# A change to a kernel

A Trainium2 kernel in raw Bass. Each change is traced through the code before it is run; then its result is given, and at the end why.

## The inputs

From the reference program:

~~~python
kernel_name = 'mk_gnn_resnorm_d1_gnn_r32_c59dbb'
_drawn_inputs = setup_inputs
def setup_inputs(seed: int=0):
    np.random.seed(seed)
    _w = jnp.asarray
    def _rec_inputs():
        import jax
        import jax.numpy as jnp
        _gk = jax.random.key(seed)
        x = -0.0003713 + 1 * jax.random.normal(jax.random.fold_in(_gk, 1), (3125, 256), jnp.float32)
        src = jax.random.randint(jax.random.fold_in(_gk, 2), (50000,), 0, 3125, jnp.int32)
        dst = jax.random.randint(jax.random.fold_in(_gk, 3), (50000,), 0, 3125, jnp.int32)
        _o = jnp.argsort(dst, stable=True)
        src = src[_o]
        dst = dst[_o]
        edge_type_8 = jax.random.randint(jax.random.fold_in(_gk, 12), (50000,), 0, 8, jnp.int32)
        return (x, src, dst, edge_type_8)
    x, src, dst, edge_type_8 = _rec_inputs()
    def _L0_gnn_setup():
        import jax, jax.numpy as jnp
        import numpy as np
        N, E = (50000, 25000)
        IN = HID = OUT = 256
        K = 3
        def _gcn_norm(edge_index, num_nodes):
            row, col = (edge_index[0], edge_index[1])
            deg = jax.ops.segment_sum(jnp.ones((edge_index.shape[1],), jnp.float32), col, num_segments=num_nodes)
            dis = jnp.where(deg > 0, jax.lax.rsqrt(jnp.maximum(deg, 1.0)), 0.0)
            return dis[row] * dis[col]
        def _tagconv(x, src, dst, norm, W, b):
            out = x @ W[0]
            h = x
            for k in range(1, K + 1):
                msg = norm[:, None] * h[src]
                h = jax.ops.segment_sum(msg, dst, num_segments=x.shape[0])
                out = out + h @ W[k]
            return out + b
        key = jax.random.key(seed)
        ks = jax.random.split(key, 9)
        s = 0.02
        return {'x': jax.random.normal(ks[0], (N, IN), dtype=jnp.float32), 'edge_index': jax.random.randint(ks[1], (2, E), 0, N, dtype=jnp.int32), 'edge_type': jax.random.randint(ks[2], (E,), 0, 8, dtype=jnp.int32), 'W1': jax.random.normal(ks[3], (K + 1, IN, HID), dtype=jnp.float32) * s, 'b1': jnp.zeros((HID,), dtype=jnp.float32), 'W2': jax.random.normal(ks[4], (K + 1, HID, HID), dtype=jnp.float32) * s, 'b2': jnp.zeros((HID,), dtype=jnp.float32), 'W3': jax.random.normal(ks[5], (K + 1, HID, OUT), dtype=jnp.float32) * s, 'b3': jnp.zeros((OUT,), dtype=jnp.float32)}
    _L0_gnn_all = _L0_gnn_setup()
    _L0_gnn_in = {k: v for k, v in _L0_gnn_all.items() if k in ('W1', 'b1', 'W2', 'b2', 'W3', 'b3')}
    del _L0_gnn_all
    return {'x': x, 'src': src, 'dst': dst, 'edge_type_8': edge_type_8, 'L0_gnn_W1': _L0_gnn_in['W1'], 'L0_gnn_b1': _L0_gnn_in['b1'], 'L0_gnn_W2': _L0_gnn_in['W2'], 'L0_gnn_b2': _L0_gnn_in['b2'], 'L0_gnn_W3': _L0_gnn_in['W3'], 'L0_gnn_b3': _L0_gnn_in['b3']}
def setup_inputs(seed=0):
    import zlib
    import numpy as np
    out = dict(_drawn_inputs(seed))
    spreads = {'L0_gnn_b1': (0.0, 0.544), 'L0_gnn_b2': (0.0, 0.1), 'L0_gnn_b3': (0.0, 0.1)}
    factors = {'L0_gnn_W1': 3.608}
    for name, (base, spread) in spreads.items():
        noise = np.random.default_rng([zlib.crc32(name.encode()), seed]).standard_normal(out[name].shape)
        drawn = base * np.exp(spread * noise) if base else spread * noise
        out[name] = jnp.asarray(drawn.astype(out[name].dtype))
    for name, factor in factors.items():
        out[name] = (out[name] * factor).astype(out[name].dtype)
    return out
~~~

## The kernel

This version passes the check below. Parts that the changes do not touch are left out, as marked.

~~~python
from contextlib import ExitStack
import concourse.bass as bass
from concourse import mybir
P = 128
N = 3125
E = 50000
F = 256
NT = 25
NP = NT * P
TAIL = N - (NT - 1) * P
GD = 4
GS = 5
GW = GS * GD
NW = -(-N // GD)
NG = -(-NW // GS)
NQ = 3
QW = 7
JW = QW * P
HP = 125
HN = N // HP
CHUNK = ((0, 2), (2, 4), (4, 7))
KEYS = NT * GD
WIN = 128
GRAN = 16
BV = 8
NB = -(-NW // BV)
NO = 3
CST = 14
WQ, WT, WP = 3, 12, 17
AHEAD = 4
AQ = (0, 1, 2, 3)
AL = (3, 8, 12, 16, 20, 23)
FAR = 10000.0
RB = 4
SC = 2048.0
SV = 16.0
EPS = 1e-5
HALF = 64
XL = 2 * NT + 16
NCH = -(-E // P)
PT = 9
LOW = 2.0 ** -10
HIGH = 60000.0
AMAX = 87.5
NAM = 4 * NT
ALU = mybir.AluOpType
ACT = mybir.ActivationFunctionType
AX = mybir.AxisListType
F32 = mybir.dt.float32
F16 = mybir.dt.float16
F8 = mybir.dt.float8e4
I32 = mybir.dt.int32
I16 = mybir.dt.int16
U8 = mybir.dt.uint8
def rows(t):
    return P if t < NT - 1 else TAIL
def schedule():
    out = [("T", 0, 0), ("T", 0, 1)]
    for t in range(NT):
        if t + 2 < NT:
            out.append(("T", 0, t + 2))
        out.append(("P", 0, 3, t))
    for L in range(3):
        for k in (2, 1, 0):
            for t in range(NT):
                out.append(("P", L, k, t))
                if k == 0 and L < 2:
                    if t >= 1:
                        out.append(("T", L + 1, t - 1))
                    if t >= 2:
                        out.append(("P", L + 1, 3, t - 2))
        if L < 2:
            out.append(("P", L + 1, 3, NT - 2))
            out.append(("T", L + 1, NT - 1))
            out.append(("P", L + 1, 3, NT - 1))
    return out
def general_path(nc, x, edges, Ws, bb, vd, out, A8, bank, cst, dg, w, g, lnb, identf, onesf, S, s_msg):
    line = []
    region = A8[:, :, :].rearrange("p a b -> p (a b)")
    at = [0]
    def take(n, dt=F32):
        v = region[:, at[0]:at[0] + 4 * n].bitcast(dt)
        at[0] += 4 * n
        return v
    gTs = take(2 * NP).rearrange("p (c n) -> p c n", c=2)
    Wf = take(2048).rearrange("p (c k n) -> p c k n", c=2, k=4)
    iot = take(PT * P)
    oh = take(PT * P)
    msg = take(F)
    srcI = take(NCH, I32)
    dstI = take(NCH, I32)
    dstF = take(NCH)
    tmI = take(NCH, I32)
    dhi = take(NCH)
    dlo = take(NCH)
    sm = take(16)
    smi = take(4, I32)
    def op(name, fn, inc=1):
        line.append((name, fn, inc))
    def loop(fns, lp):
        line.append(("loop", fns, lp))
    def opened(e):
        e.sem_inc(S["s_ld"], 1)
        e.sem_inc(S["s_turn"], 1)
    op("sp", opened, 0)
    op("sp", lambda e: e.dma_start(srcI, edges[0, :, :]), 16)
    op("sp", lambda e: e.dma_start(dstI, edges[1, :, :]), 16)
    op("pool", lambda e: e.iota(iot, pattern=[[1, PT * P]], base=0, channel_multiplier=0,
                                allow_small_or_imprecise_dtypes=True))
    op("dve", lambda e: e.tensor_copy(dstF, dstI))
    op("dve", lambda e: e.tensor_scalar(tmI, dstI, 7, None, ALU.logical_shift_right))
    op("dve", lambda e: e.tensor_copy(dhi, tmI))
    op("dve", lambda e: e.tensor_scalar(tmI, dstI, P - 1, None, ALU.bitwise_and))
    op("dve", lambda e: e.tensor_copy(dlo, tmI))
    op("dve", lambda e: e.memset(oh, 0.0))
    DG = bank[7]
    op("pe", lambda e: e.matmul(DG[:, 0:NT], oh[:, 0:P], oh[:, 0:NT], start=True, stop=False, skip_group_check=True))
    loops = [0]
    def deg_dve(e, i, n0):
        e.wait_ge(S["s_ld"], i + n0 + 1)
        e.tensor_scalar(oh[:, 0:P], iot[:, 0:P], dlo[:, bass.ds(i, 1)], None, ALU.is_equal)
        e.tensor_scalar(oh[:, P:P + NT], iot[:, 0:NT], dhi[:, bass.ds(i, 1)], None,
                        ALU.is_equal).then_inc(S["s_lp"], 1)
    def deg_pe(e, i, n0):
        e.wait_ge(S["s_lp"], i + n0 + 1)
        e.matmul(DG[:, 0:NT], oh[:, 0:P], oh[:, P:P + NT], start=False, stop=False,
                 skip_group_check=True).then_inc(S["s_ld"], 1)
    loop({"dve": deg_dve, "pe": deg_pe}, 0)
    op("dve", lambda e: e.tensor_copy(dg[:, 0, :], DG[:, 0:NT]))
    op("dve", lambda e: e.tensor_scalar(dg[:, 1, :], dg[:, 0, :], 1.0, None, ALU.max))
    op("act", lambda e: e.activation(dg[:, 2, :], dg[:, 1, :], ACT.Sqrt))
    op("dve", lambda e: e.reciprocal(dg[:, 3, :], dg[:, 1, :]))
    op("dve", lambda e: e.tensor_scalar(dg[:, 4, :], dg[:, 0, :], 1.0, None, ALU.min))
    op("dve", lambda e: e.tensor_tensor(cst[:, 0, :], dg[:, 3, :], dg[:, 4, :], ALU.mult))
    op("dve", lambda e: e.reciprocal(dg[:, 5, :], dg[:, 2, :]))
    op("dve", lambda e: e.tensor_tensor(dg[:, 6, :], dg[:, 5, :], dg[:, 1, :], ALU.mult))
    op("dve", lambda e: e.tensor_tensor(dg[:, 7, :], dg[:, 6, :], dg[:, 2, :], ALU.add))
    op("dve", lambda e: e.tensor_scalar(cst[:, 2, :], dg[:, 7, :], 0.5, None, ALU.mult))
    op("dve", lambda e: e.reciprocal(cst[:, 3, :], cst[:, 2, :]))
    wt, wu = w[:, 0, :], w[:, 1, :]
    gt, xt = g[:, 0, :], g[:, 1, :]
    def turned(t):
        for c in range(2):
            op("pe", lambda e, c=c: e.transpose(bank[6][:, c * P:(c + 1) * P], gt[:, c * P:(c + 1) * P],
                                                identf[:, :]))
        op("dve", lambda e: e.tensor_copy(gTs[:, :, t * P:(t + 1) * P],
                                          bank[6][:, 0:F].rearrange("p (c m) -> p c m", c=2)))
    def project(L, k, t, acc, first):
        for c in range(2):
            op("pe", lambda e, c=c: e.matmul(acc, gTs[:, c, t * P:(t + 1) * P], Wf[:, c, k, :],
                                             start=(first and c == 0), stop=False, skip_group_check=True))
    def v_out(t, acc, b):
        op("dve", lambda e: e.tensor_scalar(wt, acc, cst[:, 0, t:t + 1], None, ALU.mult))
        op("sp", lambda e: e.dma_start(vd[b][t * P:(t + 1) * P, :], wt), 16)
# ... lines 155 to 175 left out
                def hop_dve(e, i, n0, q=q):
                    e.wait_ge(S["s_ld"], i + n0 + 1)
                    e.tensor_copy(smi[:, 0:1], srcI[:, bass.ds(i, 1)])
                    e.tensor_scalar(sm[:, 0:1], dstF[:, bass.ds(i, 1)], float(-q * PT * P), None,
                                    ALU.add).then_inc(S["s_lp"], 1)
                    e.wait_ge(S["s_lp"], 2 * i + n0 + n0 - NCH + 1)
                    e.tensor_scalar(oh, iot, sm[:, 0:1], None, ALU.is_equal).then_inc(S["s_lp"], 1)
                def hop_pool(e, i, n0, ms=s_msg[loops[0] - 1], src=vd[(k + 1) % 2 if k < 2 else 1]):
                    e.wait_ge(S["s_lp"], 2 * i + n0 + n0 - NCH + 1)
                    e.sem_inc(S["s_pl"], 1)
                    e.indirect_dma_start(msg, None, src[:, :],
                                         bass.IndirectOffsetOnAxis(ap=smi[:, 0:1], axis=0)).then_inc(ms, 16)
                def hop_pe(e, i, n0, ms=s_msg[loops[0] - 1], tiles=tiles, accs=accs):
                    e.wait_ge(S["s_lp"], 2 * i + n0 + n0 - NCH + 2)
                    e.wait_ge(ms, i * 16 + 16)
                    for n, t in enumerate(tiles):
                        mm = e.matmul(accs[t], oh[:, n * P:(n + 1) * P], msg, start=False, stop=False,
                                      skip_group_check=True)
                    mm.then_inc(S["s_ld"], 1)
# ... lines 195 to 246 left out
    return run
def groups_of(t):
    last = [-1] + [min(NG - 1, (P * (i + 1) - 1) // GW) for i in range(NT)]
    return list(range(last[t] + 1, last[t + 1] + 1)) if t < NT else []
def trailing(sched, empty, split):
    out = []
    held = None
    for it in sched:
        if it[0] == "T":
            out.append(it)
            continue
        L, k, t = it[1:]
        if k == 2 and held:
            out.append(held)
            held = None
        if (L, k) == (0, 2):
            gs = [("B", gi) for gi in groups_of(t + 1)]
            before = ("P", 0, 2, t - 1), ("V", 0, 2, t - 1)
            out += (gs[:empty] + ([before[0]] if t else []) + gs[empty:split] + ([before[1]] if t else [])
                    + gs[split:])
            if t == NT - 1:
                out += [it, ("V",) + it[1:]]
            continue
        out.append(it)
        if held:
            out.append(held)
        held = ("V",) + it[1:] if k > 0 else None
        if held and (L, k) != (0, 3):
            out.append(held)
            held = None
    return out
def bass_tag_gnn_layernorm(nc, x, table, heads, edges, Ws, bs, vd, degd, out):
    SCHED = schedule()
    pe_no, v_no, t_no = {}, {}, {}
    for it in SCHED:
        if it[0] == "T":
            t_no[it[1:]] = len(t_no)
        else:
            pe_no[it[1:]] = len(pe_no)
            if it[2] > 0:
                v_no[it[1:]] = len(v_no)
    p_of = {e: key for key, e in pe_no.items()}
    vbuf = {(L, k): (L + 3 - k) % 2 for L in range(3) for k in (3, 2, 1)}
    with ExitStack() as ctx:
        def sb(name, shape, dt):
            return ctx.enter_context(nc.sbuf_tensor(name, shape, dt))
        def ps(name, shape, dt):
            return ctx.enter_context(nc.psum_tensor(name, shape, dt))
        def sem(name):
            return ctx.enter_context(nc.semaphore(name))
        A8 = sb("A8", [P, NT, NP], F8)
        V = [sb(f"V{i}", [P, NT, 512], F16) for i in range(2)]
        AT = sb("AT", [P, NP], F16)
# ... lines 300 to 306 left out
        thS = sb("thS", [P, GD + 1], F32)
        cS = sb("cS", [P, len(AQ), GD + 1], F32)
        cD = sb("cD", [P, len(AQ), GD], F32)
        dgw = sb("dgw", [P, QW, GD], F32)
        dgT = sb("dgT", [NT, P], F32)
# ... lines 312 to 328 left out
        OB = w12[:, 0:NO * P * BV].rearrange("p (r j v) -> p r j v", r=NO, v=BV)
        OK = w12[:, 3072:3072 + NO * KEYS * BV].rearrange("p (r j v) -> p r j v", r=NO, v=BV)
# ... lines 331 to 335 left out
        LT = ([v0[:, i * JW:(i + 1) * JW] for i in range(14)] + [g1[:, i * JW:(i + 1) * JW] for i in range(10)]
              + [AT[:, 0:JW]])
        iotaJ = AT[:, JW:2 * JW]
        G = g1[:, 8960:8960 + 4 * JW].bitcast(I32).rearrange("p (q s e) -> p q s e", q=QW, s=2)
# ... lines 340 to 356 left out
        PB = [bank[bank_of[e]] for e in range(len(p_of))]
        TB = bank[3:5]
        BB = bank[5:7]
        names = ("s_h s_w s_b s_cst s_cnt s_idx s_gat s_wk s_ki s_kt s_kb s_ka s_lt s_la s_hs s_vis s_ev s_ob s_dw s_dr s_dz s_dt s_wq s_wi s_deg s_dg s_sq s_cs "
                 "s_whi s_wp s_x s_ps s_a1 s_d1 s_a2 s_v s_gx s_g s_tp s_th s_tl s_z s_ln s_sd s_o s_dd s_st s_ck s_pk s_flag s_turn s_lp s_ld s_pl s_at s_sg s_dl").split()
        S = {n: sem(n) for n in names}
# ... lines 363 to 369 left out
        def ending(eng, name):
            eng.wait_ge(S["s_flag"], 1)
            bad = eng.value_load(flag[0:1, 0:1], min_val=0, max_val=1)
            with eng.If(bad != 0):
                general(eng, name)
        @block.sync
        def _(sp):
            def store(t):
                sp.wait_ge(S["s_o"], t + 1)
                sp.dma_start(out[t * P:t * P + rows(t), :], g[0:rows(t), t % RB, :]).then_inc(s_ol[t % RB], 16)
# ... lines 380 to 388 left out
            sp.dma_start(degd.rearrange("(q p w) -> p q w", q=QW, w=GD), dgw[:, :, :]).then_inc(S["s_dr"], 16)
            sp.wait_ge(S["s_dr"], 16)
            sp.dma_start(dgT[:, :], degd[0:NP].rearrange("(a b) -> a b", b=P)).then_inc(S["s_dt"], 16)
            for i in range(RB, XL):
                if i < NT + RB:
                    sp.wait_ge(S["s_gx"], i - RB + 1)
                elif i < NT + 16 + RB:
                    sp.wait_ge(S["s_wq"], 3 * (i - RB - NT) + 3)
                else:
                    sp.wait_ge(S["s_z"], i - RB - NT - 16 + 1)
                if NT <= i < NT + 16:
                    L, c, k = 1 + (i - NT) // 8, (i - NT) // 4 % 2, (i - NT) % 4
                    sp.dma_start(xr[:, i % RB, :], Ws[L][k, c * P:(c + 1) * P, :]).then_inc(s_xl[i % RB], 16)
                    continue
                t = i if i < NT else i - NT - 16
                sp.dma_start(xr[0:rows(t), i % RB, :], x[t * P:t * P + rows(t), :]).then_inc(s_xl[i % RB], 16)
                if i - NT - 16 - RB >= 0:
                    store(i - NT - 16 - RB)
            for t in range(NT - RB, NT):
                store(t)
            for i in range(RB):
                sp.wait_ge(s_ol[i], 16 * len(range(i, NT, RB)))
            ending(sp, "sp")
        @block.gpsimd
        def _(pool):
            iota = dict(channel_multiplier=0, allow_small_or_imprecise_dtypes=True)
            pool.memset(ones16[:, 0:1], 1.0).then_inc(S["s_cst"], 1)
            pool.iota(iotaJ, pattern=[[1, JW]], base=0, **iota).then_inc(S["s_cst"], 1)
            pool.memset(ones16[:, 1:2], 0.5).then_inc(S["s_cst"], 1)
            pool.iota(thr[:, 0, :], pattern=[[GD * P, QW]], base=0, channel_multiplier=GD,
                      allow_small_or_imprecise_dtypes=True).then_inc(S["s_cst"], 1)
            pool.wait_ge(S["s_cst"], 4)
            pool.tensor_scalar(thr[:, 1, :], thr[:, 0, :], 1.5, 0.0, ALU.add, ALU.add).then_inc(S["s_cst"], 1)
            pool.iota(thS[:, :], pattern=[[-2, GD + 1]], base=GD, **iota).then_inc(S["s_cst"], 1)
            pool.memset(identf[:, :], 0.0).then_inc(S["s_cst"], 1)
            pool.wait_ge(S["s_cst"], 7)
            pool.affine_select(out=identf[:, :], in_=identf[:, :], compare_op=ALU.not_equal, fill=1.0, base=0,
                               pattern=[[-1, P]], channel_multiplier=1).then_inc(S["s_cst"], 1)
            pool.iota(iotaB, pattern=[[1, P], [0, BV]], base=0, **iota).then_inc(S["s_cst"], 1)
            pool.memset(want[:, 0:1], float(E)).then_inc(S["s_cst"], 1)
            pool.memset(want[:, 1:2], 0.0).then_inc(S["s_cst"], 1)
            pool.memset(want[:, 2:3], 15.0).then_inc(S["s_cst"], 1)
            pool.memset(onesf[:, :], 1.0).then_inc(S["s_cst"], 1)
            pool.memset(A8[:, :, (NG - 1) * GW:NP], 0.0).then_inc(S["s_cst"], 1)
            pool.wait_ge(S["s_idx"], 1)
            for c, (q0, q1) in enumerate(CHUNK):
                for q in range(q0, q1):
                    pool.indirect_dma_start(G[:, q, :, :].rearrange("p s e -> p (s e)"), None, table[:, :],
                                            bass.IndirectOffsetOnAxis(ap=idx[:, q:q + 1], axis=0)).then_inc(s_gl[c], 16)
            pool.wait_ge(S["s_w"], 32)
            hl = Whl[:, 0].rearrange("p c k n -> p (c k) n")
            pool.tensor_scalar(Wsc, Wraw, SV * SC, None, ALU.mult).then_inc(S["s_wp"], 1)
            pool.wait_ge(S["s_whi"], 1)
            pool.wait_ge(S["s_wp"], 1)
            pool.tensor_scalar(Wraw, hl[:, :, 0:F], SC, None, ALU.mult).then_inc(S["s_wp"], 1)
            pool.wait_ge(S["s_wp"], 2)
            pool.tensor_tensor(hl[:, :, F:512], Wsc, Wraw, ALU.subtract).then_inc(S["s_wp"], 1)
            pool.wait_ge(S["s_cs"], 1)
            for t in range(NT):
                pool.wait_ge(s_xl[t % RB], 16 * (t // RB + 1))
                if t >= RB:
                    pool.wait_ge(S["s_tp"], t - RB + 1)
                pool.tensor_scalar(g[:, t % RB, :], xr[:, t % RB, :], cst[:, 2, t:t + 1], 0.0, ALU.mult,
                                   ALU.add).then_inc(S["s_gx"], 1)
            for t in range(NT):
                pool.wait_ge(S["s_ev"], groups_of(t)[-1] + 1)
                src = A8[0:HALF, NT - 1, t * P:(t + 1) * P]
                pool.tensor_copy(AT[0:HALF, t * P:(t + 1) * P], src).then_inc(S["s_at"], 1)
                pool.wait_ge(S["s_at"], 2 * t + 1)
                pool.tensor_scalar(AT[HALF:P, t * P:(t + 1) * P], AT[0:HALF, t * P:(t + 1) * P], 1.0 / SC, 0.0, ALU.mult,
                                   ALU.add).then_inc(S["s_at"], 1)
            for i in range(16):
                L, c, k = 1 + i // 8, i // 4 % 2, i % 4
                raw = xr[:, (NT + i) % RB, :]
                pool.wait_ge(S["s_wi"], i + 1)
                pool.tensor_scalar(raw, raw, SV, 0.0, ALU.mult, ALU.add).then_inc(S["s_wq"], 1)
                pool.wait_ge(S["s_wq"], 3 * i + 1)
                pool.tensor_tensor(raw, raw, Whl[:, L, c, k, 0:F], ALU.subtract).then_inc(S["s_wq"], 1)
                pool.wait_ge(S["s_wq"], 3 * i + 2)
                pool.tensor_scalar(Whl[:, L, c, k, F:512], raw, SC, 0.0, ALU.mult, ALU.add).then_inc(S["s_wq"], 1)
            ending(pool, "pool")
        @block.scalar
        def _(act):
            act.wait_ge(S["s_cst"], 1)
            act.activation(lnb[:, 0, 0:1], ones16[:, 0:1], ACT.Sign)
            act.wait_ge(S["s_cst"], 2)
            act.wait_ge(S["s_hs"], 2)
            for i in AL:
                act.activation(LT[i][0:HP, :], iotaJ[0:HP, :], ACT.Sign, bias=hb[:, i:i + 1]).then_inc(S["s_la"], 1)
            act.wait_ge(S["s_w"], 32)
            act.activation(Whl[:, 0].rearrange("p c k n -> p (c k) n")[:, :, 0:F], Wraw, ACT.Copy,
                           scale=SV).then_inc(S["s_whi"], 1)
            act.wait_ge(S["s_cst"], CST)
            for c, (q0, q1) in enumerate(CHUNK):
                n0, n1 = q0 * P, min(q1 * P, NB * BV)
                act.wait_ge(S["s_dl"], c + 1)
                for q in [q for q in AQ if q0 <= q < q1]:
                    for i in range(GD + 1):
                        n = (q * (GD + 1) + i) * P
                        act.activation(v0[:, n:n + P], gf[:, q * P:(q + 1) * P], ACT.Sign, scale=2.0,
                                       bias=thS[:, i:i + 1], accum_out=cS[:, q, i:i + 1]).then_inc(S["s_sg"], 1)
                act.wait_ge(S["s_kt"], c + 1)
                act.activation(KBb[:, n0:n1], TB[1][:, 0:n1 - n0], ACT.Copy).then_inc(S["s_ka"], 1)
            act.activation(thS[:, 0:2], onesf[:, :], ACT.Sqrt)
            def columns(gi):
                n = min(GS, NW - gi * GS)
                act.wait_ge(S["s_vis"], gi + 1)
                act.activation(A8[:, :, gi * GW:gi * GW + n * GD].rearrange("p a (g w) -> p a g w", w=GD),
                               BB[gi % 2][:, 0:n * KEYS].rearrange("p (g a w) -> p a g w", a=NT, w=GD),
                               ACT.Copy, saturate=False).then_inc(S["s_ev"], 1)
            for gi in groups_of(0):
                columns(gi)
            act.wait_ge(S["s_dg"], 2)
            act.activation(dg[:, 2, :], dg[:, 1, :], ACT.Sqrt).then_inc(S["s_sq"], 1)
            act.wait_ge(S["s_cs"], 1)
            for it in trailing(SCHED, 1, 3):
                if it[0] == "B":
                    columns(it[1])
                    continue
                if it[0] == "T":
                    _, L, t = it
                    j = t_no[(L, t)]
                    act.wait_ge(S["s_tp"], j + 1)
                    act.activation(gT[:, t, :, 0, :], TB[j % 2][:, 0:F].rearrange("p (c m) -> p c m", c=2),
                                   ACT.Copy, scale=1.0 / SC).then_inc(S["s_th"], 1)
                    continue
                what, L, k, t = it
                e = pe_no[(L, k, t)]
                if what == "V":
                    v = v_no[(L, k, t)]
                    act.wait_ge(S["s_d1"], e + 1)
                    r = P if t < NT - 1 else HALF
                    act.activation(V[vbuf[(L, k)]][0:r, t, 0:F], PB[e][0:r, 0:F], ACT.Copy,
                                   scale=1.0 / SC).then_inc(S["s_a2"], 1)
                    if (L, k) == (0, 1) and t < 16:
                        i = NT + t
                        act.wait_ge(s_xl[i % RB], 16 * (i // RB + 1))
                        act.wait_ge(S["s_vis"], NG)
                        act.activation(Whl[:, 1 + t // 8, t // 4 % 2, t % 4, 0:F], xr[:, i % RB, :], ACT.Copy,
                                       scale=SV).then_inc(S["s_wi"], 1)
                    continue
                act.wait_ge(S["s_ps"], e + 1)
                if e >= RB:
                    act.wait_ge(S["s_d1"], e - RB + 1)
                lo = PB[e][:, F:512]
                if k > 0:
                    sc = cst[:, 0, t:t + 1]
                elif L < 2:
                    sc = 1.0 / SV
                else:
                    sc = cst[:, 4, t:t + 1]
                act.activation(t1[:, e % RB, :], lo, ACT.Copy, scale=sc).then_inc(S["s_a1"], 1)
                if k == 0 and L == 2:
                    act.wait_ge(S["s_ln"], t + 1)
                    act.activation(lnb[:, t % RB, 8:9], lnb[:, t % RB, 7:8], ACT.Sqrt).then_inc(S["s_sd"], 1)
            ending(act, "act")
        @block.tensor
        def _(pe):
            pe.wait_ge(S["s_cst"], 3)
            def emptied(was):
                if was[1] > 0:
                    pe.wait_ge(S["s_v"], v_no[was] + 1)
                else:
                    pe.wait_ge(S["s_d1"], pe_no[was] + 1)
            def build(gi):
                if gi == len(groups_of(0)):
                    emptied(p_of[last_init])
                if gi >= 2:
                    pe.wait_ge(S["s_ev"], gi - 1)
                for k in range(min(GS, NW - gi * GS)):
                    vis = GS * gi + k
                    b = vis // BV
                    if k == 0 or vis % BV == 0:
                        pe.wait_ge(S["s_ob"], 2 * b + 2)
                    mm = pe.matmul(BB[gi % 2][:, k * KEYS:(k + 1) * KEYS], OB[:, b % NO, :, vis % BV],
                                   OK[:, b % NO, :, vis % BV], start=(k == 0), stop=True, skip_group_check=True)
                mm.then_inc(S["s_vis"], 1)
            for i in range(HN):
                on_act = sum(a <= i for a in AL)
                if i in AL:
                    pe.wait_ge(S["s_la"], on_act)
                else:
                    pe.wait_ge(S["s_lt"], i + 1 - on_act)
                for q in range(QW):
                    mm = pe.matmul(bank[7][:, q:q + 1], LT[i][0:HP, q * P:(q + 1) * P], ones16[0:HP, int(i in AL):int(i in AL) + 1],
                                   start=(i == 0 and q == 0), stop=(i == HN - 1), skip_group_check=True)
            mm.then_inc(S["s_cnt"], 1)
            pe.wait_ge(S["s_cst"], CST)
            for c, (q0, q1) in enumerate(CHUNK):
                pe.wait_ge(S["s_ki"], c + 1)
                pe.wait_ge(S["s_kb"], c)
                pe.wait_ge(S["s_ka"], c)
                for m in range(2):
                    for q in range(q1 - q0):
                        src = tf[:, 384 * m + q * P:384 * m + (q + 1) * P]
                        mm = pe.transpose(TB[m][:, q * P:(q + 1) * P], src, identf[:, :])
                mm.then_inc(S["s_kt"], 1)
            for gi in groups_of(0):
                build(gi)
            pe.wait_ge(S["s_dt"], 16)
            pe.transpose(bank[7][:, 0:NT], dgT[:, :], identf[0:NT, 0:NT]).then_inc(S["s_deg"], 1)
            pe.wait_ge(S["s_wp"], 3)
            def work(it, within={}):
                if it[0] == "T":
                    _, L, t = it
                    j = t_no[(L, t)]
                    if L == 0:
                        pe.wait_ge(S["s_gx"], t + 1)
                    else:
                        pe.wait_ge(S["s_g"], j - NT + 1)
                    if j >= 2:
                        pe.wait_ge(S["s_tl"], j - 1)
                    for c in range(2):
                        mm = pe.transpose(TB[j % 2][:, c * P:(c + 1) * P], g[:, j % RB, c * P:(c + 1) * P],
                                          identf[:, :])
                    mm.then_inc(S["s_tp"], 1)
                    return
                _, L, k, t = it
                e = pe_no[(L, k, t)]
                if e in user:
                    emptied(p_of[user[e]])
                elif bank_of[e] > 4:
                    pe.wait_ge(S["s_ev"], len(groups_of(0)))
                if (L, k, t) == (0, 1, 0):
                    pe.wait_ge(S["s_ev"], NG)
                if (L, k, t) == (1, 3, 0):
                    pe.wait_ge(S["s_wq"], 48)
                if k == 3:
                    pe.wait_ge(S["s_tl"], t_no[(L, t)] + 1)
                acc = PB[e]
                for c in range(2):
# ... lines 620 to 623 left out
                if k < 3:
                    src = V[vbuf[(L, k + 1)]]
                    coming = groups_of(t + 1) if (L, k) == (0, 2) else []
                    if (L, k) == (0, 2):
                        pe.wait_ge(S["s_ev"], groups_of(t)[-1] + 1)
                    for a in range(NT):
                        for other in within.get(a, ()):
                            work(other)
                        if (L, k, t) == (0, 2, 0):
                            for gi in coming[2 * (a - NT + 4):2 * (a - NT + 4) + 2] if a >= NT - 4 else ():
                                build(gi)
                        elif a % 3 == 0 and a // 3 < len(coming):
                            build(coming[a // 3])
                        if t == 0:
# ... lines 638 to 647 left out
                if (L, k, t) == (2, 0, 13):
                    pe.wait_ge(S["s_ck"], 1)
                    pe.transpose(bank[7][0:15, 0:P], chk[:, 0:15], identf[:, :]).then_inc(S["s_pk"], 1)
                if (L, k, t) == (2, 0, 18):
                    pe.wait_ge(S["s_ck"], 2)
                    pe.matmul(bank[7][0:1, 128:130], onesf[:, 0:1], chk[:, 15:17], start=True, stop=True)
                    pe.matmul(bank[7][0:1, 130:131], onesf[0:15, 0:1], chk[0:15, 21:22], start=True,
                              stop=True).then_inc(S["s_pk"], 1)
            within = {}
            for it in SCHED:
                k, t = (3, it[2]) if it[0] == "T" else it[2:]
                if k == 3 and it[1] == 0 and t >= AHEAD + 2 * (it[0] == "T"):
                    within.setdefault(t - AHEAD - 2 * (it[0] == "T"), []).append(it)
                elif it[1] > 0 and (t == NT - 1 and k == 3 or k == 3 and t == NT - 2 and it[0] == "P"):
                    within.setdefault(WT if it[0] == "T" else WP if t == NT - 1 else WQ, []).append(it)
                elif (k, t) == (2, 0):
                    work(it, within)
                    within = {}
                else:
                    work(it)
            ending(pe, "pe")
        @block.vector
        def _(dve):
            dve.wait_ge(S["s_h"], 16)
            dve.tensor_scalar(hs, hI, 1.0 / GD, None, ALU.mult).then_inc(S["s_hs"], 1)
            dve.wait_ge(S["s_hs"], 1)
            dve.wait_ge(S["s_cst"], 2)
            dve.tensor_scalar(hb, hs, -1.0, -0.125, ALU.mult, ALU.add).then_inc(S["s_hs"], 1)
            for i in range(HN):
                if i in AL:
                    continue
                dve.tensor_scalar(LT[i][0:HP, :], iotaJ[0:HP, :], hs[:, i:i + 1], None, ALU.is_gt).then_inc(S["s_lt"], 1)
            dve.wait_ge(S["s_cnt"], 1)
            dve.tensor_scalar(idx[:, 0:QW], bank[7][:, 0:QW], 0.5 * HP * len(AL) - 1.0, 0.0, ALU.add, ALU.max).then_inc(S["s_idx"], 1)
            kk = 0
            def link(ins):
                nonlocal kk
                kk += 1
                ins.then_inc(S["s_wk"], 1)
                dve.wait_ge(S["s_wk"], kk)
            dve.wait_ge(S["s_cst"], CST)
            junk = 0
            for c, (q0, q1) in enumerate(CHUNK):
                dve.wait_ge(s_gl[c], 16 * (q1 - q0))
                n = q1 - q0
                def part(ap, at):
                    return ap[:, at:at + n * P].rearrange("p (q e) -> p q e", q=n)
                s_, d_ = G[:, q0:q1, 0, :], G[:, q0:q1, 1, :]
                ai, bi = part(wf.bitcast(I32), 0), part(wf.bitcast(I32), 384)
                kf, sq, dl = part(wf, 0), part(wf, 384), part(gf, q0 * P)
                link(dve.tensor_tensor(dl, d_, thr[:, 1, q0:q1].unsqueeze(2).broadcast_to([P, n, P]), ALU.subtract))
                dve.sem_inc(S["s_dl"], 1)
                for q in [q for q in range(q0, q1) if q not in AQ]:
                    for i in range(GD):
                        last = dve.tensor_scalar(v0[:, 3072 + junk * P:3072 + (junk + 1) * P], gf[:, q * P:(q + 1) * P],
                                                 i - 1.5, None, ALU.is_equal, ALU.add, accum_out=dgw[:, q, i:i + 1])
                        junk += 1
                if c == 2:
                    last.then_inc(S["s_dw"], 1)
                    dve.wait_ge(S["s_sg"], len(AQ) * (GD + 1))
                    link(dve.tensor_tensor(cD[:, :, :], cS[:, :, 0:GD], cS[:, :, 1:GD + 1], ALU.subtract))
                    dve.tensor_scalar(dgw[:, 0:len(AQ), :], cD[:, :, :], 0.5, None, ALU.mult).then_inc(S["s_dw"], 1)
                link(dve.tensor_scalar(bi, s_, P - 1, None, ALU.bitwise_and))
                link(dve.tensor_scalar(ai, s_, 7, None, ALU.logical_shift_right))
                if c:
                    dve.wait_ge(S["s_kt"], c)
                link(dve.tensor_copy(part(tf, 384), bi))
                link(dve.tensor_tensor(sq, dl, dl, ALU.mult))
                link(dve.scalar_tensor_tensor(kf, ai, float(GD), dl, ALU.mult, ALU.add))
                link(dve.tensor_scalar(sq, sq, 2.5, FAR, ALU.is_gt, ALU.mult))
                dve.tensor_tensor(part(tf, 0), kf, sq, ALU.add).then_inc(S["s_ki"], 1)
                n0, n1 = q0 * P, min(q1 * P, NB * BV)
                dve.wait_ge(S["s_kt"], c + 1)
                dve.tensor_scalar(KKb[:, n0:n1], TB[0][:, 0:n1 - n0], 1.5, None, ALU.add).then_inc(S["s_kb"], 1)
            nb = 0
            def onehots(gi):
                nonlocal nb
                while nb < NB and BV * nb <= GS * (gi + 1) - 1:
                    if nb == 0:
                        dve.wait_ge(S["s_kb"], len(CHUNK))
                        dve.wait_ge(S["s_ka"], len(CHUNK))
                    if nb >= NO:
                        dve.wait_ge(S["s_vis"], (BV * (nb - NO) + BV - 1) // GS + 1)
                    at = slice(BV * nb, BV * (nb + 1))
                    dve.tensor_tensor(OB[:, nb % NO, :, :], iotaB, KBb[:, at].unsqueeze(1).broadcast_to([P, P, BV]),
                                      ALU.is_equal).then_inc(S["s_ob"], 1)
                    dve.tensor_tensor(OK[:, nb % NO, :, :], iotaB[:, 0:KEYS, :],
                                      KKb[:, at].unsqueeze(1).broadcast_to([P, KEYS, BV]),
                                      ALU.is_equal).then_inc(S["s_ob"], 1)
                    nb += 1
            for gi in groups_of(0):
                onehots(gi)
            nd = 0
            def dl_(ins):
                nonlocal nd
                nd += 1
                ins.then_inc(S["s_dd"], 1)
                dve.wait_ge(S["s_dd"], nd)
            dve.wait_ge(S["s_deg"], 1)
            dve.tensor_copy(dg[:, 0, :], bank[7][:, 0:NT]).then_inc(S["s_dg"], 1)
            dve.wait_ge(S["s_dg"], 1)
            dve.tensor_scalar(dg[:, 1, :], dg[:, 0, :], 1.0, None, ALU.max).then_inc(S["s_dg"], 1)
            dve.wait_ge(S["s_dg"], 2)
            dl_(dve.reciprocal(dg[:, 3, :], dg[:, 1, :]))
            dl_(dve.tensor_scalar(dg[:, 4, :], dg[:, 0, :], 1.0, None, ALU.min))
            dl_(dve.tensor_tensor(cst[:, 0, :], dg[:, 3, :], dg[:, 4, :], ALU.mult))
            dl_(dve.tensor_scalar(cst[:, 1, :], cst[:, 0, :], SC, None, ALU.mult))
            dve.wait_ge(S["s_sq"], 1)
            dl_(dve.reciprocal(dg[:, 5, :], dg[:, 2, :]))
            dl_(dve.tensor_tensor(dg[:, 6, :], dg[:, 5, :], dg[:, 1, :], ALU.mult))
            dl_(dve.tensor_tensor(dg[:, 7, :], dg[:, 6, :], dg[:, 2, :], ALU.add))
            dl_(dve.tensor_scalar(cst[:, 2, :], dg[:, 7, :], 0.5 * SC, None, ALU.mult))
            dl_(dve.reciprocal(dg[:, 5, :], dg[:, 7, :]))
            dl_(dve.tensor_scalar(cst[:, 3, :], dg[:, 5, :], 2.0 / SV, None, ALU.mult))
            dve.tensor_scalar(cst[:, 4, :], dg[:, 5, :], 2.0 / (SV * SC), None, ALU.mult).then_inc(S["s_cs"], 1)
            onehots(len(groups_of(0)) + 2)
            dve.wait_ge(S["s_cs"], 1)
            dve.wait_ge(S["s_b"], 48)
            nst = nam = 0
            def largest(col, ap, axis):
                nonlocal nst
                dve.tensor_reduce(stat[:, col:col + 1], ap, axis, ALU.max,
                                  apply_absolute_value=True).then_inc(S["s_st"], 1)
                nst += 1
            def verdict(part):
                if part == 0:
                    verdict_maxima()
                elif part == 1:
                    verdict_ranges()
                else:
                    dve.wait_ge(S["s_pk"], 2)
                    dl_(dve.tensor_copy(chk[0:1, 24:27], bank[7][0:1, 128:131]))
                    dl_(dve.tensor_tensor(chk[0:1, 28:31], chk[0:1, 24:27], want[:, 0:3], ALU.not_equal))
                    dve.tensor_reduce(flag[:, 0:1], chk[0:1, 28:31], AX.X, ALU.max).then_inc(S["s_flag"], 1)
            def verdict_maxima():
                assert nam == NAM
                dve.wait_ge(S["s_st"], nst)
                dl_(dve.tensor_reduce(chk[:, 0:12], stat[:, 0:12 * NT].rearrange("p (m t) -> p m t", t=NT), AX.X,
                                      ALU.max))
                dl_(dve.tensor_copy(chk[:, 12:15], stat[:, 12 * NT:12 * NT + 3]))
                dl_(dve.tensor_reduce(chk[:, 15:16], dg[:, 0, :], AX.X, ALU.add))
                dl_(dve.tensor_reduce(chk[:, 17:18], ast[:, :], AX.X, ALU.max))
                dve.tensor_scalar(chk[:, 16:17], chk[:, 17:18], AMAX, None, ALU.is_ge).then_inc(S["s_ck"], 1)
            def verdict_ranges():
                dve.wait_ge(S["s_pk"], 1)
                dl_(dve.tensor_reduce(chk[0:15, 18:19], bank[7][0:15, 0:P], AX.X, ALU.max))
                dl_(dve.tensor_scalar(chk[0:15, 19:20], chk[0:15, 18:19], LOW, None, ALU.is_ge))
                dl_(dve.tensor_scalar(chk[0:15, 20:21], chk[0:15, 18:19], HIGH, None, ALU.is_le))
                dve.tensor_tensor(chk[0:15, 21:22], chk[0:15, 19:20], chk[0:15, 20:21],
                                  ALU.mult).then_inc(S["s_ck"], 1)
            for it in trailing(SCHED, 3, 5):
                if it[0] == "B":
                    onehots(it[1])
                    continue
                if it[0] == "T":
                    _, L, t = it
                    j = t_no[(L, t)]
                    dve.wait_ge(S["s_th"], j + 1)
                    dve.scalar_tensor_tensor(gT[:, t, :, 1, :], gT[:, t, :, 0, :], -SC,
                                             TB[j % 2][:, 0:F].rearrange("p (c m) -> p c m", c=2),
                                             ALU.mult, ALU.add).then_inc(S["s_tl"], 1)
                    if L:
                        largest(9 * NT + j, gT[:, t, :, 0, :], AX.XY)
                    continue
                what, L, k, t = it
                e = pe_no[(L, k, t)]
                hi = PB[e][:, 0:F]
                we = w[:, t % 2, :]
                if k > 0:
                    v = v_no[(L, k, t)]
                    vb = V[vbuf[(L, k)]]
                if what == "V":
                    dve.wait_ge(S["s_a2"], v + 1)
                    if t < NT - 1:
                        lo, r = vb[:, t, F:512], P
                    else:
                        lo, r = vb[HALF:P, t, 0:F], HALF
                    dve.scalar_tensor_tensor(lo, vb[0:r, t, 0:F], -SC, hi[0:r, :], ALU.mult,
                                             ALU.add).then_inc(S["s_v"], 1)
                    if (L, k) not in ((0, 3), (0, 2)):
                        if t == NT - 1:
                            dve.wait_ge(S["s_v"], v + 1)
                        largest(v, vb[:, t, 0:F], AX.X)
                    if (L, k) == (0, 1):
                        largest(9 * NT + t, gT[:, t, :, 0, :], AX.XY)
                        largest(v_no[(0, 2, t)], V[vbuf[(0, 2)]][:, t, 0:F], AX.X)
                    if (L, k) == (1, 1) and t < 3:
                        largest(12 * NT + t, Whl[:, t].rearrange("p c k n -> p (c k) n")[:, :, 0:F], AX.XY)
                    if k < 3 and L > 0 and nam < NAM:
                        a_, i_ = nam // 4, nam % 4
                        dve.tensor_reduce(ast[:, nam:nam + 1], A8[:, a_, 800 * i_:800 * i_ + 800].bitcast(U8), AX.X,
                                          ALU.max).then_inc(S["s_st"], 1)
                        nam += 1
                        nst += 1
                    continue
                if k > 0:
                    if (L, k) == (0, 1):
                        largest(v_no[(0, 3, t)], vb[:, t, 0:F], AX.X)
                    dve.wait_ge(S["s_a1"], e + 1)
                    dve.scalar_tensor_tensor(hi, hi, cst[:, 1, t:t + 1], t1[:, e % RB, :], ALU.mult,
                                             ALU.add).then_inc(S["s_d1"], 1)
                elif L < 2:
                    j = t_no[(L + 1, t)]
                    dve.wait_ge(S["s_a1"], e + 1)
                    dl_(dve.scalar_tensor_tensor(t2[:, t % 2, :], bb[:, L, :], cst[:, 2, t:t + 1],
                                                 t1[:, e % RB, :], ALU.mult, ALU.add))
                    dve.scalar_tensor_tensor(we, hi, SC / SV, t2[:, t % 2, :], ALU.mult,
                                             ALU.add).then_inc(S["s_d1"], 1)
                    dve.wait_ge(S["s_d1"], e + 1)
                    dve.wait_ge(S["s_tp"], j - RB + 1)
                    dve.tensor_scalar(g[:, j % RB, :], we, 0.0, None, ALU.max).then_inc(S["s_g"], 1)
                else:
                    i = NT + 16 + t
                    if t in (10, 15, 20):
                        verdict((t - 10) // 5)
                    dve.wait_ge(s_xl[i % RB], 16 * (i // RB + 1))
                    r = rows(t)
                    dve.tensor_tensor(t2[:, t % 2, :], xr[:, i % RB, :], bb[:, 2, :], ALU.add).then_inc(S["s_z"], 1)
                    dve.wait_ge(S["s_a1"], e + 1)
                    dve.scalar_tensor_tensor(we, hi, cst[:, 3, t:t + 1], t1[:, e % RB, :], ALU.mult,
                                             ALU.add).then_inc(S["s_d1"], 1)
                    dve.wait_ge(S["s_d1"], e + 1)
                    dve.wait_ge(S["s_z"], t + 1)
                    dl_(dve.tensor_tensor(we, we, t2[:, t % 2, :], ALU.add))
                    ln = lnb[:, t % RB, :]
                    dl_(dve.bn_stats(ln[:, 0:6], we))
                    dl_(dve.bn_aggr(ln[:, 6:8], ln[:, 0:6]))
                    dve.tensor_scalar(ln[:, 7:8], ln[:, 7:8], EPS, None, ALU.add).then_inc(S["s_ln"], 1)
                    dve.wait_ge(S["s_sd"], t + 1)
                    dl_(dve.reciprocal(ln[:, 9:10], ln[:, 8:9]))
                    dl_(dve.scalar_tensor_tensor(ln[:, 10:11], ln[:, 9:10], ln[:, 7:8], ln[:, 8:9], ALU.mult, ALU.add))
# ... lines 879 to 885 left out
def kernel(**inputs):
# ... lines 887 to 905 left out
    ap = {k: nc.dram_tensor("in_" + k, v.shape, _mybir.dt.from_np(v.dtype), kind="ExternalInput").ap()
          for k, v in arrays.items()}
    out = nc.dram_tensor("out_0", (N, F), _mybir.dt.float32, kind="ExternalOutput").ap()
    degd = nc.dram_tensor("degd", (JW * GD,), _mybir.dt.float32, kind="Internal").ap()
    vd = [nc.dram_tensor(f"vd{i}", (NP, F), _mybir.dt.float32, kind="Internal").ap() for i in range(2)]
# ... lines 911 to 915 left out
~~~

## The check

Each version is built for the chip and then run in the instruction-level simulator with its race detector on. The run must end, and the outputs must be finite and agree with the reference within bounds. A version can fail by a data race, a semaphore race, a deadlock, NaN or inf, wrong values, a read of memory that it has not written, or a refusal by the build. The simulator fills memory that was never written with NaN and refuses most reads of bytes that still belong to an earlier tile.

## Change 1, to the kernel above

~~~diff
--- before.py
+++ after.py
@@ -26,7 +26,7 @@
 NB = -(-NW // BV)
 NO = 3
 CST = 14
-WQ, WT, WP = 3, 12, 17
+WQ, WT, WP = 2, 9, 15
 AHEAD = 4
 AQ = (0, 1, 2, 3)
 AL = (3, 8, 12, 16, 20, 23)
@@ -760,7 +760,7 @@
             dl_(dve.reciprocal(dg[:, 5, :], dg[:, 7, :]))
             dl_(dve.tensor_scalar(cst[:, 3, :], dg[:, 5, :], 2.0 / SV, None, ALU.mult))
             dve.tensor_scalar(cst[:, 4, :], dg[:, 5, :], 2.0 / (SV * SC), None, ALU.mult).then_inc(S["s_cs"], 1)
-            onehots(len(groups_of(0)) + 2)
+            onehots(len(groups_of(0)) + 4)
             dve.wait_ge(S["s_cs"], 1)
             dve.wait_ge(S["s_b"], 48)
             nst = nam = 0
~~~

### Trace

1. Hunk 1 alters `WQ, WT, WP` from 3, 12, 17 to 2, 9, 15. These are the keys in `within` at which PE slips the last k=3 items (P t=23, T t=24, P t=24) of layers 1 and 2 into `work(("P", L, 2, 0))`. They touch `TB`, the `PB` banks and waits on `s_tl`, `s_g`, `s_v`/`s_d1`. Hunk 2 alters `onehots(len(groups_of(0)) + 2)` to `+ 4` on DVE, before its SCHED loop. It touches `OB`, `OK`, `s_ob` and the wait on `s_vis`.

2. Hunk 1, ordering. SCHED ends a layer with P(L,0,24), T(L+1,23), P(L+1,3,22), P(L+1,3,23), T(L+1,24), P(L+1,3,24), then P(L+1,2,0). Keys 2 < 9 < 15 keep the order of the three moved items. Does an earlier slot wait on something that PE issues later? P(3,23) waits `s_tl` of T 23, already issued. T 24 waits `s_g`, which DVE gives after P(L,0,24), also issued, and `s_tl >= j - 1`, which concerns T 22. P(3,24) waits `s_tl` of T 24, issued at a=9.

3. Hunk 1, consumers. P(2,0) needs V tile 23 at a=23 and tile 24 at a=24; their producers are issued at 2 and 15, well before. The per-a waits under `if t == 0:` and the tables `user` and `bank_of` lie in omitted lines. On the printed lines no cycle arises, and DVE still takes these items in SCHED order, as `trailing` emits them. The layer 0 items use their own keys through `AHEAD`, so they do not move.

4. Hunk 2, sizes. NW = ceil(3125/4) = 782, NG = ceil(782/5) = 157, NB = ceil(782/8) = 98. `groups_of(0)` ends at 127 // 20 = 6, so it has 7 groups, 0 to 6. Its loop calls up to `onehots(6)`: 8·nb <= 34, so batches 0 to 4 are made.

5. Batches for the changed call. With +2, `onehots(9)`: 8·nb <= 49, giving batches 5 and 6. With +4, `onehots(11)`: 8·nb <= 59, and 8·7 = 56, so batch 7 is made as well.

6. Waits in those batches, from `dve.wait_ge(S["s_vis"], (BV * (nb - NO) + BV - 1) // GS + 1)`:
   - nb=3: 7//5+1 = 2.
   - nb=4: 15//5+1 = 4.
   - nb=5: 23//5+1 = 5.
   - nb=6: 31//5+1 = 7.
   - nb=7: 39//5+1 = 8.

   Seven is met by groups 0 to 6. Eight needs group 7 built.

7. Can PE build group 7 while DVE stands there? The printed increments of `s_vis` come only from `mm.then_inc(S["s_vis"], 1)` in `build`. PE runs `for gi in groups_of(0): build(gi)`, which gives 7. Its next waits are `s_dt`, then `s_wp`, then SCHED: T(0,0), T(0,1), T(0,2). The printed T branch holds no build.

8. T(0,2) has j=2, so `pe.wait_ge(S["s_tl"], j - 1)` needs `s_tl >= 1`. The increment of `s_tl` is on DVE's `scalar_tensor_tensor` in its T branch, inside `for it in trailing(SCHED, 3, 5)`. That loop follows `onehots(11)` in DVE's program, and DVE is waiting for `s_vis >= 8`. Group 7 comes only later, as `coming` in P(0,2,0) at a=21, so PE cannot reach it.

9. Could another engine break the cycle? ACT waits `s_tp` for its T items and `s_vis` for columns, and increments neither `s_tl` nor `s_vis`. Pool scales g up to t=3 and then waits `s_tp` for T(0,0) and onward, and gives neither semaphore. The cycle DVE (`s_vis >= 8`) to PE (`s_tl >= 1`) to DVE stays closed. Even past T(0,2), `build(7)` would wait through `emptied(p_of[last_init])` on a bank that earlier work filled.

10. Weighing: hunk 1 shows no fault on the printed lines. Hunk 2 makes a wait cycle that holds on every schedule and depends on no data. It is met before any layer output. DVE should stop at batch 7 and PE at T(0,2), so the run is expected to end in a deadlock.

Verdict before the run: it deadlocks (chance of passing: 3 in 100).

### Result

The version deadlocked.

~~~text
DeadlockException: Deadlock detected!
simulate(): machine quiescent with 32 timeline(s) still parked — deadlock:
  core 0 I-15317: parked on SemWait { wait: SyncWait { sync_type: semaphore, id: 115, ant_name: Some("s_vis"), wait_mode: sem_ge_imm, wait_value: Some(8), wait_reg: None }, receive_overhead_ns: 7 }
  core 0 I-1735: parked on SemWait { wait: SyncWait { sync_type: semaphore, id: 138, ant_name: Some("s_tp"), wait_mode: sem_ge_imm, wait_value: Some(3), wait_reg: None }, receive_overhead_ns: 8 }
[cut]
~~~

## Trying a fix

Steps 5 to 9 found it: DVE's `s_vis` wait for 8 is batch 7 of the `+ 4` call; `s_tp` 3 needs the stuck T(0,2); the rest is cut. The call must end before visit 56. `+ 3` does; a fourth slot at `NO` would overrun `OK` at 3072.

~~~diff
--- before.py
+++ after.py
@@ -761,5 +761,5 @@
             dl_(dve.tensor_scalar(cst[:, 3, :], dg[:, 5, :], 2.0 / SV, None, ALU.mult))
             dve.tensor_scalar(cst[:, 4, :], dg[:, 5, :], 2.0 / (SV * SC), None, ALU.mult).then_inc(S["s_cs"], 1)
-            onehots(len(groups_of(0)) + 4)
+            onehots(len(groups_of(0)) + 3)
             dve.wait_ge(S["s_cs"], 1)
             dve.wait_ge(S["s_b"], 48)
~~~

`onehots(10)` admits 8·nb <= 54, so it ends at batch 6, whose wait for 7 is met by groups 0 to 6. Batch 7 then comes from the B items ahead of P(0,2,0), where PE can build group 7 without it. The batches equal those of `+ 2`, so the slots bring no new risk. What remains is the earlier 2, 9, 15 placement, whose bank tables and per-tile waits are left out; its order and producers hold on the printed lines. Chance of passing: 92 in 100.

The patched version passed the check.

The run confirms that ending the early call at batch 6 removes the wait cycle, and that the keys 2, 9, 15 pass with it; it was not run on a chip. The patch cures the fault. It gives up the early batch 7: `+ 3` makes the same batches as `+ 2`, so what is left of hunk 2 has no effect. Hunk 1 is kept whole. A fourth slot would bring the wait of batch 7 down to 7, but `OK` would have to move up in `w12`, whose size is in left-out lines; that was not tried.

## Why change 1 failed

A wait's increment must not lie behind the waiter. The rule comes from the code: what DVE waits for from PE before its schedule loop must be given by work that PE can issue without that loop. Before the change, the bound 8·nb <= 49 kept the batch that needs group 7 out of the early call.

A chip should hang in the same way: the semaphores are the kernel's own, and the Trainium skill's page on debugging hangs lists unsatisfiable semaphore waits among the usual causes (not run).

The trace in hindsight. The forecast of the trace was right. Steps 5 to 8 decided it, and their batch bounds, the five `s_vis` values and the place of group 7 at a=21 hold when recounted. Step 3 rested on left-out lines for `user`, `bank_of` and the waits under `if t == 0:`, and said so. The deadlocked run stopped before PE reached the items that `WQ, WT, WP` place. The patched version ran through those items with 2, 9, 15 and passed, which bears out steps 2 and 3.

To carry over. When a producer is made to run further ahead through a ring of slots before a schedule starts, compute the slot-free wait of the last batch it now admits, and check that the increment it needs is reachable without anything the producer issues later.
